# A change to a kernel

A Trainium2 kernel in raw Bass. Each change is traced through the code before it is run; then its result is given, and at the end why.

## The inputs

From the reference program:

~~~python
kernel_name = 'mk_prb_d2_jaxref_r8_741ee9'
~~~

The reference program's inputs, by name, type and shape:

~~~text
L0_attn_x: float32 [4, 1024, 128]
L0_attn_wq: float32 [128, 128]
L0_attn_bq: float32 [128]
L0_attn_wk: float32 [128, 128]
L0_attn_bk: float32 [128]
L0_attn_wv: float32 [128, 128]
L0_attn_bv: float32 [128]
L0_attn_wo: float32 [128, 128]
L0_attn_bo: float32 [128]
L0_ffn_router_w: float32 [7, 128]
L0_ffn_routing_bias: float32 [7]
L0_ffn_sw1: float32 [352, 128]
L0_ffn_sw2: float32 [128, 352]
L0_ffn_sw3: float32 [352, 128]
L0_ffn_ew1: float32 [7, 352, 128]
L0_ffn_ew2: float32 [7, 128, 352]
L0_ffn_ew3: float32 [7, 352, 128]
L1_attn_w_in: float32 [384, 128]
L1_attn_b_in: float32 [384]
L1_attn_w_out: float32 [128, 128]
L1_attn_b_out: float32 [128]
L1_ffn_theta: float32 [128, 128]
L1_ffn_phi: float32 [128, 128]
L1_ffn_theta_noise: float32 [128, 128]
L1_ffn_phi_noise: float32 [128, 128]
~~~

## The kernel

This version passes the check below. Parts that the changes do not touch are left out, as marked.

~~~python
from contextlib import ExitStack
import concourse.bass as bass
import numpy as np
from concourse import mybir
F32 = mybir.dt.float32
BF16 = mybir.dt.bfloat16
I32 = mybir.dt.int32
U32 = mybir.dt.uint32
ALU = mybir.AluOpType
ACT = mybir.ActivationFunctionType
AX = mybir.AxisListType.X
P = 128
# ... lines 13 to 20 left out
E, I = 7, 352
# ... lines 22 to 64 left out
RING = 3
AUX = 3
# ... lines 67 to 90 left out
    before = [piece for places in ROOT_PIECES[:group] for widths in places for piece in widths]
    return ROOT_STEPS * (len(before) + sum(map(len, ROOT_PIECES[group][:place + 1])))
PACKS = {
    "early": {"full": {"wq0": D, "wk0": D, "wv0": D, "blk": 64, "rw": E, "bq0": 1, "bk0": 1},
# ... lines 95 to 98 left out
    "limit": {"full": {"gq1": D, "gk1": D, "heads": D, "hq1": 1, "hk1": 1}},
# ... lines 100 to 113 left out
class Order:
    def __init__(self, full, free, tiles):
        self.full, self.free, self.tiles = full, free, tiles
        self.made, self.turn, self.slot, self.of = [0] * len(full), [0] * len(free), 0, {}
    def again(self):
        new = Order(self.full, self.free, self.tiles)
        new.made, new.turn, new.slot, new.of = list(self.made), list(self.turn), self.slot, dict(self.of)
        return new
    def begin(self, pe, key, slot=None):
        if slot is None:
            slot, self.slot = self.slot, (self.slot + 1) % RING
        if self.turn[slot]:
            pe.wait_ge(self.free[slot], self.turn[slot])
        kind = int(slot == AUX)
        self.made[kind], self.turn[slot] = self.made[kind] + 1, self.turn[slot] + 1
        self.of[key] = (kind, self.made[kind], slot, self.turn[slot])
        return self.tiles[slot]
    def fills(self, key):
        return self.full[self.of[key][0]]
    def filled(self, eng, key):
        kind, made, slot, _ = self.of[key]
        eng.wait_ge(self.full[kind], made)
        return self.tiles[slot]
    def release(self, key):
        return self.free[self.of[key][2]]
    def emptied(self, eng, key):
        _, _, slot, turn = self.of[key]
# ... lines 141 to 145 left out
def build(nc, d):
    with ExitStack() as ctx, ExitStack() as scores_ctx, ExitStack() as room:
        left = lambda n, s, t=F32: ctx.enter_context(nc.sbuf_tensor(n, s, t))
        right = lambda n, s, t=F32: room.enter_context(nc.sbuf_tensor(n, s, t, side="right"))
        sem = lambda n: nc.alloc_semaphore(name=n)
        def packed(pack, alloc):
            out = {}
            for kind, widths in PACKS[pack].items():
                tile, at_col = alloc(f"{pack}_{kind}", [P, sum(widths.values())]), 0
# ... lines 155 to 174 left out
        S = [scores(f"scores{i}", [P, CH * N]) for i in range(GROUP - 1)]
        with ExitStack() as own:
            setup = lambda n, s, t=F32: own.enter_context(nc.sbuf_tensor(n, s, t))
            ang, noise, turns = (setup(n, [P, 2, D]) for n in ("ang", "noise", "turns"))
            limit = packed("limit", setup)
# ... lines 180 to 191 left out
        early = packed("early", right)
# ... lines 193 to 219 left out
        ring = [psum(ctx, f"ring{i}", [P, N]) for i in range(RING)]
# ... lines 221 to 232 left out
        ring_free = [sem(f"ring_free{i}") for i in range(RING + 1)]
# ... lines 234 to 238 left out
        root_first, gram_half, turn_half, q_heads, q_rest, k_heads, squares, sum_heads = (
            sem(n) for n in ("root_first", "gram_half", "turn_half", "q_heads", "q_rest", "k_heads", "squares",
                             "sum_heads"))
# ... lines 242 to 272 left out
        first_order = Order([ring_full, aux_full], ring_free, [*(r[:] for r in ring), aux[:]])
# ... lines 274 to 343 left out
        def pe_project0(pe, o, b, name):
            tile = o.begin(pe, (name + "0", b))
            o.emptied(pe, ("turn0", b))
            for cols in HALVES:
                mm = nc.tensor.matmul(tile[:, cols], early["w" + name + "0"], xt0[:, cols], start=True, stop=True)
            mm.then_inc(ring_full, 1)
        def pe_value0(pe, o, b):
            tile = o.begin(pe, ("v0", b))
            for t in range(NT):
                mm = nc.tensor.matmul(tile[:, t * P:(t + 1) * P], xt0[:, t * P:(t + 1) * P], early["wv0"],
                                      start=True, stop=True)
            mm.then_inc(ring_full, 1)
        def pe_route0(pe, o, b):
            tile = o.begin(pe, ("route0", b))
            for t in range(NT):
                mm = nc.tensor.matmul(tile[:, t * 8:t * 8 + E], xt0[:, t * P:(t + 1) * P], early["rw"],
                                      start=True, stop=True)
            mm.then_inc(ring_full, 1)
        def pe_sums0(pe, o, b):
# ... lines 363 to 365 left out
            for i, cols in enumerate(HALVES[::-1]):
                if b == 0:
                    pe.wait_ge(squares, i + 1)
                nc.tensor.matmul(tile[0:32, cols], early["blk"][:, 0:32], sq[:, cols], start=True, stop=True)
            for i, cols in enumerate(HALVES):
                if b == 0:
                    pe.wait_ge(squares, i + 3)
                mm = nc.tensor.matmul(tile[32:64, cols], early["blk"][:, 32:64], sk[:, cols], start=True, stop=True)
# ... lines 374 to 406 left out
        def dve_keep_k0(dve, o, b):
            tile = o.filled(dve, ("k0", b))
            dve.wait_ge(k_split, b)
            nc.vector.tensor_scalar(kf0[:], tile, early["bk0"], None, ALU.add).then_inc(o.release(("k0", b)), 1)
        def dve_keep_v0(dve, o, b):
            tile = o.filled(dve, ("v0", b))
            dve.wait_ge(v_stored, 16 * b) if b else dve.wait_ge(filled_const, 3)
            for t in range(NT):
                va = nc.vector.tensor_tensor(vt[:, :, t, 0:HD], tile[:, t * P:(t + 1) * P].rearrange("p (h e) -> p h e", e=HD),
                                             early["bv0"].rearrange("p (h e) -> p h e", e=HD), ALU.add)
# ... lines 417 to 447 left out
        def act_first(act, o):
# ... lines 449 to 451 left out
            tile = o.tiles[o.of[("turn0", 0)][2]]
# ... lines 453 to 464 left out
            nc.scalar.activation(sk[:, HALVES[0]], tile[:, HALVES[0]], ACT.Square, bias=early["bk0"]).then_inc(squares, 1)
            act.wait_ge(k_heads, 1)
            nc.scalar.activation(sk[:, HALVES[1]], tile[:, HALVES[1]], ACT.Square, bias=early["bk0"]).then_inc(squares, 1)
# ... lines 468 to 488 left out
        def dve_first(dve, o, chain):
            tile = o.filled(dve, ("k0", 0))
            nc.vector.tensor_scalar(kp0[:, 0, HALVES[1]], tile[:, HALVES[1]], early["bk0"], None, ALU.add
                                    ).then_inc(k_heads, 1)
            dve.wait_ge(squares, 3)
            nc.vector.tensor_scalar(kp0[:, 0, HALVES[0]], tile[:, HALVES[0]], early["bk0"], None, ALU.add
# ... lines 495 to 497 left out
            nc.vector.scalar_tensor_tensor(out=kf0[:], in0=tile, scalar=early["bk0"], in1=kp0[:, 0, :],
# ... lines 499 to 655 left out
        cnt, ranks, run = part(P, TOK, E), part(P, TOK, E), [part(P, TOK, E) for _ in range(2)]
# ... lines 657 to 854 left out
        def dve_keep_up(dve, o, v, between=iter(())):
            for j in range(JOBS):
                for _ in range(CHOOSE_STEPS[j]):
# ... lines 858 to 1272 left out
                        nc.vector.tensor_reduce(top, ring[0][:], axis=AX, op=ALU.max).then_inc(g1_max, 1)
                        eng.wait_ge(g1_max, k + 1)
                        nc.vector.tensor_scalar(neg, top, -SCALE1, None, ALU.mult).then_inc(g1_neg, 1)
                        eng.wait_ge(g1_exp, k + 1)
                    if which == "act":
                        eng.wait_ge(g1_neg, k + 1)
                        if h == 0 and i == 0 and u >= 2:
                            eng.wait_ge(weighed, u - 1)
                        nc.scalar.activation(ring[0][:], ring[0][:], ACT.Exp, scale=SCALE1, bias=neg,
                                             accum_out=den[u % 2][:, h, i:i + 1]).then_inc(g1_exp, 1)
            if which == "dve":
                dve_weigh(eng, u, (0, NT), u + 1, g1_exp, GROUP * NT * (u + 1))
        SUMS_AT = {1: CHG - 1, 2: 8, 3: 8}
        CHOOSE_ROUND, PLACE_ROUND = FIRST_JOBS, FIRST_JOBS + 1
        CHOOSE_STEPS = [3, 1, 1, 1, 1, 1, 1]
        TOKENS_AT = CHG - 4
        DOWN_AT = [range(0, 4), range(4, JOBS), (), ()]
        UP_AT = [(), range(0, 1), range(1, 5), range(5, JOBS)]
        ATT1_ROUND, ADD1_ROUND, TURN1_ROUND = LAST_JOBS + 1, LAST_JOBS + 2, GROUPS - 1
        LAST_VALUES_AT = [3, 3, 4, 5, 6, 8, 9, 10]
        LAST_OUT_AT, LAST_TURN_AT, LAST_DIVIDE_AT = 10, 14, 13
        FTURN_AT, ATURN_AT, AWO_AT, FWO_AT = 10, 18, 26, 36
        ADD_AT, STATS1_AT, NORMAL_AT, TURN1_AT = 31, 47, 57, 68
        Q1_AT, K1_AT, SPLIT1_AT, V1_AT, MIX_AT = 79, 88, (92, 94, 96, 98), 97, (108, 120)
        MAG_HEAD, STORE1_HEAD, STORE_RESULT_HEAD = 2, 12, 6
        WEIGH_LAST_AT = [LAST_GROUP + GROUP * hi for _, hi in LAST_PARTS[:-1]]
        TURN_LAST_AT, KEEP_LAST_AT = [WEIGH_LAST_AT[0] + 4, H * NT - 2], [WEIGH_LAST_AT[0] + 5, H * NT - 4]
        WO_LAST_AT, ADD_LAST_AT = WEIGH_LAST_AT[0] + 8, [H * NT - 6, H * NT - 2]
        def at_once(steps):
            for _ in steps:
                pass
        def pe_prepare1(pe, o, b):
            at_once(pe_turn1(pe, o, b, None))
            for name in "qk":
                at_once(pe_project1(pe, o, b, name, None))
            at_once(pe_value1(pe, o, b, None))
            for i in range(2):
                at_once(pe_mix(pe, o, b, i, None))
        def by_guard(eng, general, fast):
            eng.wait_ge(flag_ready, 1)
            exceeded = eng.value_load(flag[0:1, 0:1], min_val=0, max_val=1)
            with eng.If(exceeded != 0):
                general(eng)
            with eng.Else():
                fast(eng)
        def clear_stacks1(pool):
            for i in range(GROUP):
                nc.gpsimd.memset(stk1[i][:].rearrange("r s t -> r (s t)").bitcast(F32), 0.0).then_inc(zeroed1, 1)
        def count_turns(pool, steps):
            pool.wait_ge(angles_in, 64)
            steps.step(nc.gpsimd.tensor_tensor(ang[:, :, :], ang[:, :, :], noise[:, :, :], ALU.add))
            steps.wait()
            for i, quarter in ((0, 0.25), (1, 0.0)):
                steps.step(nc.gpsimd.tensor_scalar(turns[:, i, :], ang[:, i, :],
                                                   float(1 / (2 * np.pi)), quarter, ALU.mult, ALU.add))
            steps.wait()
            steps.step(nc.gpsimd.tensor_scalar(turns[:, :, :], turns[:, :, :], MAGIC, None, ALU.add))
            steps.wait()
            steps.step(nc.gpsimd.tensor_scalar(turns[:, :, :], turns[:, :, :], MAGIC, None, ALU.subtract))
        def take_turns(pool, steps, size):
            steps.step(nc.gpsimd.tensor_scalar(noise[:, :, :], turns[:, :, :], -size, None, ALU.mult))
            steps.wait()
            steps.step(nc.gpsimd.tensor_tensor(ang[:, :, :], ang[:, :, :], noise[:, :, :], ALU.add))
            steps.wait()
        def reduce_angles(pool, steps):
            take_turns(pool, steps, TWO_PI[2])
            steps.step(nc.gpsimd.tensor_scalar(ang[:, 0, :], ang[:, 0, :], float(np.pi / 2), None, ALU.add))
            steps.wait()
            nc.gpsimd.tensor_scalar(ang[:, :, :], ang[:, :, :], 3.1415925, -3.1415925, ALU.min, ALU.max
                                    ).then_inc(reduced, 1)
        orders = []
        block = ctx.enter_context(nc.Block())
        @block.tensor
        def _(pe):
            o = first_order
            pe.wait_ge(early_in, 16)
            tile = o.begin(pe, ("gram", 0))
            for i, w in enumerate((early["wq0"], early["wk0"], limit["gq1"], limit["gk1"])):
                if i == 2:
                    pe.wait_ge(limit_in, 16)
# ... lines 1353 to 1362 stand in the diff
            tile = o.begin(pe, ("count", 0), AUX)
            pe.wait_ge(held, 2)
            nc.tensor.matmul(tile[0:1, 512:516], ones_col, within[:], start=True, stop=True).then_inc(aux_full, 1)
            pe_sums0(pe, o, 0)
            pe_value0(pe, o, 0)
            pe_route0(pe, o, 0)
            def general(pe):
                o = general_order
                for s in range(CHG):
                    pe_scores0(pe, o, 0, *divmod(s, CH))
                for b in range(1, B):
                    pe_turn0(pe, o, b)
                    for name in "qk":
                        pe_project0(pe, o, b, name)
                    pe_value0(pe, o, b)
                    pe_route0(pe, o, b)
                    pe_sums0(pe, o, b)
                o.all_free(pe)
                general0(pe, "pe")
                pe.wait_ge(g_att, NT * HEADS + 1)
                pe_rank(pe, o)
                for v in range(FIRST_JOBS, LAST_JOBS + 1):
                    pe_tokens(pe, o, v)
                    pe_up(pe, o, v)
                    pe_down(pe, o, v)
                for b in range(B):
                    at_once(pe_turn_att(pe, o, b, None))
                    at_once(pe_project_att(pe, o, b, None))
                    pe_prepare1(pe, o, b)
                o.all_free(pe)
                for u in range(GROUPS):
                    general1(pe, "pe", u)
                pe.wait_ge(g1_exp, HEADS * NT)
                for b in range(B):
                    at_once(pe_turn_end(pe, o, b, None))
                    at_once(pe_project_end(pe, o, b, None))
            def fast(pe):
                o = fast_order
                for r in range(GROUPS):
                    for s in range(CHG):
                        place, j = divmod(s, CH)
                        if r:
                            pe_values0(pe, r - 1, place, j)
                            if j == 3 and place:
                                pe_turn_out0(pe, r - 1, place - 1)
                        pe_scores0(pe, o, r, place, j)
                        if 1 <= r < B and s == SUMS_AT[r]:
                            pe_sums0(pe, o, r)
                        if FIRST_JOBS < r <= LAST_JOBS and s == TOKENS_AT:
                            pe_tokens(pe, o, r)
                    if FIRST_JOBS < r <= LAST_JOBS + 1:
                        pe_down(pe, o, r - 1)
                    if r:
                        pe_turn_out0(pe, r - 1, GROUP - 1)
                    if r < B - 1:
                        pe_turn0(pe, o, r + 1)
                        for name in "qk":
                            pe_project0(pe, o, r + 1, name)
                        pe_value0(pe, o, r + 1)
                        pe_route0(pe, o, r + 1)
                    if r == FIRST_JOBS:
                        pe_tokens(pe, o, r)
                    if FIRST_JOBS <= r <= LAST_JOBS:
                        pe_up(pe, o, r)
                    if r == CHOOSE_ROUND:
                        pe_rank(pe, o)
                    if r == ATT1_ROUND:
                        at_once(pe_turn_att(pe, o, 0, None))
                        at_once(pe_project_att(pe, o, 0, None))
                    if r == TURN1_ROUND:
                        pe_prepare1(pe, o, 0)
                for place in range(GROUP - 1):
                    for j in range(CH):
                        pe_values0(pe, GROUPS - 1, place, j)
                        if j == 3 and place:
                            pe_turn_out0(pe, GROUPS - 1, place - 1)
                for i in range(RING):
                    pe_scores1(pe, o, 0, i)
                pe_turn_out0(pe, GROUPS - 1, GROUP - 2)
                for b in range(B):
                    for s in range(H * NT):
# ... lines 1444 to 1446 left out
                        if b or s >= RING:
# ... lines 1448 to 1450 left out
                        if b:
                            if s == FTURN_AT:
                                turn_end = pe_turn_end(pe, o, b - 1, AUX)
                            if s in (FTURN_AT, FTURN_AT + 2):
                                next(turn_end)
                            if s == FWO_AT:
                                project_end = pe_project_end(pe, o, b - 1, AUX)
                            if FWO_AT <= s < FWO_AT + 5:
                                next(project_end)
                        if b + 1 < B:
                            if s == ATURN_AT:
                                if b == 0:
                                    pe.wait_ge(att_ready, HEADS)
                                turn_att = pe_turn_att(pe, o, b + 1, AUX)
                            if s in (ATURN_AT, ATURN_AT + 2):
                                next(turn_att)
                            if s == AWO_AT:
                                project_att = pe_project_att(pe, o, b + 1, AUX)
                            if AWO_AT <= s < AWO_AT + 5:
                                next(project_att)
                            if s == TURN1_AT:
                                turn = pe_turn1(pe, o, b + 1, AUX)
                            if s in (TURN1_AT, TURN1_AT + 3):
                                next(turn)
                            if s == Q1_AT:
                                project_q = pe_project1(pe, o, b + 1, "q", AUX)
                            if s in (Q1_AT, Q1_AT + 2):
                                next(project_q)
                            if s == K1_AT:
                                project_k = pe_project1(pe, o, b + 1, "k", AUX)
                            if s in (K1_AT, K1_AT + 2):
                                next(project_k)
                            if s == V1_AT:
                                value = pe_value1(pe, o, b + 1, AUX)
                            if V1_AT <= s < V1_AT + 4:
                                next(value)
                            for i, start in enumerate(MIX_AT):
                                if s == start:
                                    mix = pe_mix(pe, o, b + 1, i, AUX)
                                if s in range(start, start + 8, 2):
                                    next(mix)
                        if b == B - 1:
                            for i in range(2):
                                if s == TURN_LAST_AT[i]:
                                    turn_last = pe_turn_last(pe, o, i, AUX)
                                if s in (TURN_LAST_AT[i], TURN_LAST_AT[i] + 1 - i):
                                    next(turn_last)
                            if s == WO_LAST_AT:
                                project_last = pe_project_last(pe, o, 0, AUX)
# ... lines 1500 to 1509 left out
        def _(sp):
            load_first_tokens(sp)
            sp.dma_start(fixed["full"][:], d["fixed_full"]).then_inc(fixed_in, 16)
            load_tokens(sp, first_order, 1)
# ... lines 1514 to 1662 left out
        def _(act):
            act.dma_start(early["full"][:], d["early_full"]).then_inc(early_in, 16)
            act.dma_start(limit["full"][:], d["limit_full"]).then_inc(limit_in, 16)
# ... lines 1666 to 1668 left out
            act_first(act, first_order)
# ... lines 1670 to 1705 left out
        def _(pool):
            rows = early["rows"]
# ... lines 1708 to 1822 left out
        def _(dve):
# ... lines 1824 to 1836 left out
            for i, biases in enumerate((early["full"][:, -2:], limit["full"][:, -2:])):
# ... lines 1838 to 1841 left out
            nc.vector.tensor_scalar(early["wq0"], early["wq0"], -2.0, None, ALU.mult)
            nc.vector.tensor_scalar(bq0s, early["bq0"], -2.0, None, ALU.mult).then_inc(scaled, 1)
# ... lines 1844 to 1847 left out
            tile = first_order.filled(dve, ("gram", 0))
            nc.vector.scalar_tensor_tensor(out=bias_part[:], in0=tile[:, 512:516], scalar=1.0 / 16.0, in1=sizes[:],
                                           op0=ALU.mult, op1=ALU.mult)
            nc.vector.tensor_copy(masked[:], tile[:, 0:4 * P]).then_inc(first_order.release(("gram", 0)), 1)
            first_order.emptied(dve, ("gram", 0))
# ... lines 1853 to 1855 left out
            for i in range(4):
                piece = masked[:, i * P:(i + 1) * P]
                g = nc.vector.scalar_tensor_tensor(out=piece, in0=piece, scalar=1.0, in1=limit["heads"],
# ... lines 1859 to 1869 left out
            dve_first_q(dve, first_order)
            tile = first_order.filled(dve, ("count", 0))
            nc.vector.tensor_reduce(counted_in[:], tile[0:1, 512:516], axis=AX, op=ALU.add
                                    ).then_inc(first_order.release(("count", 0)), 1)
            first_order.emptied(dve, ("count", 0))
# ... lines 1875 to 1877 left out
            dve_first(dve, first_order, chain)
            dve.wait_ge(rows_in, 32)
            dve_keep_v0(dve, first_order, 0)
            dve_keep_route0(dve, first_order, 0)
# ... lines 1882 to 1911 left out
            def general(dve):
# ... lines 1913 to 1923 left out
                for _ in dve_choose(dve, chain):
# ... lines 1925 to 2040 left out
def kernel(L0_attn_x, L0_attn_wq, L0_attn_bq, L0_attn_wk, L0_attn_bk, L0_attn_wv, L0_attn_bv,
# ... lines 2042 to 2062 left out
    arrays = {
        "x": np.asarray(L0_attn_x).reshape(B * N, D),
        "wq0": np.asarray(L0_attn_wq).T, "wk0": np.asarray(L0_attn_wk).T,
# ... lines 2066 to 2082 left out
    arrays["gq1"], arrays["gk1"] = arrays["wq1"], arrays["wk1"]
    arrays["heads"] = np.kron(np.eye(H, dtype=np.float32), np.ones((HD, HD), np.float32))
    arrays["hq1"], arrays["hk1"] = arrays["bq1"], arrays["bk1"]
    for pack, kinds in PACKS.items():
        for kind, widths in kinds.items():
            arrays[f"{pack}_{kind}"] = np.concatenate([arrays.pop(n) for n in widths], axis=1)
# ... lines 2089 to 2104 left out
~~~

## The check

Each version is built for the chip and then run in the instruction-level simulator with its race detector on. The run must end, and the outputs must be finite and agree with the reference within bounds. A version can fail by a data race, a semaphore race, a deadlock, NaN or inf, wrong values, a read of memory that it has not written, or a refusal by the build. The simulator fills memory that was never written with NaN and refuses most reads of bytes that still belong to an earlier tile. The race detector takes semaphore waits and drains, with what follows from them, as order. Queue order serves between TensorE's matmuls and transposes, except in the row-tile case below; on another engine it does not order a compute instruction's write after an earlier compute instruction's read, whatever the distance. It also counts as data races, when nothing orders them, two engines on one PSUM bank and 32-partition quadrant, reads included; two matmuls from different row tiles of one tiling mode into one bank and quadrant; and two Pool instructions in which different Q7 cores both read or both write the same 16 partitions, the cores being counted from each operand's start partition. A wait on an engine's compute instruction covers its earlier compute instructions. Most reads of SBUF or PSUM bytes last written under another tensor's name are refused, padding included.

## Change 1, to the kernel above

~~~diff
--- before.py
+++ after.py
@@ -1353,10 +1353,16 @@
                 mm = nc.tensor.matmul(tile[:, i * P:(i + 1) * P], w, w, start=True, stop=True)
                 if i == 1:
                     mm.then_inc(gram_half, 1)
+            spare = first_order.tiles[AUX]
+            def keep_busy(products):
+                for _ in range(products):
+                    nc.tensor.matmul(spare[:, 0:P], early["wq0"], early["wq0"], start=True, stop=True)
             pe.wait_ge(held, 1)
             nc.tensor.matmul(tile[:, 512:516], limit["heads"], sizes[:], start=True, stop=True).then_inc(ring_full, 1)
+            keep_busy(9)
             pe.wait_ge(fixed_in, 16)
             pe_turn0(pe, o, 0)
+            keep_busy(2)
             pe.wait_ge(scaled, 1)
             pe_project0(pe, o, 0, "q")
             pe_project0(pe, o, 0, "k")
~~~

### Trace

1. The diff has three places.
   - `spare = first_order.tiles[AUX]` and the helper `keep_busy(products)`: each product writes `spare[:, 0:P]` in the aux PSUM tile and reads `early["wq0"]` twice. It has no semaphore.
   - `keep_busy(9)` goes after the `limit["heads"]`/`sizes` matmul, before `pe.wait_ge(fixed_in, 16)`.
   - `keep_busy(2)` goes after `pe_turn0(pe, o, 0)`, before `pe.wait_ge(scaled, 1)`.

2. Helper, index and shape. `AUX = 3`, and `first_order` is built with `[*(r[:] for r in ring), aux[:]]`. The ring has three entries, so index 3 is the aux AP. `spare[:, 0:P]` is 128 fp32 columns, 512 bytes, inside one 2 KiB bank. The operands are the same SBUF slice that the gram loop already passes as `w, w` for i = 0, and the output is PSUM. The operands are legal for TensorE.

3. Does writing the aux tile without `begin` disturb its bookkeeping? `begin` is not called, so `made[1]` and `turn[3]` stay 0. The later `o.begin(pe, ("count", 0), AUX)` finds turn 0 and does not wait. Its matmul writes `tile[0:1, 512:516]`, which starts at byte 2048, the second bank. The eleven products write the first bank. No printed line between them reads aux on another engine. The Trainium skill's PSUM page says matmuls start and complete in program order, so PSUM writes land in issue order. The DVE reader of "count" waits on `aux_full`, whose matmul comes after all eleven. Each product has `start=True`, so no stale partial sum is carried, and no printed line reads the products. The PSUM side closes.

4. Semaphore counts. The products increment nothing. `ring_full` is incremented by the matmul before them, so the gram counts are as before. No wait was removed or moved, so no new cycle of waits arises.

5. Who writes `early["wq0"]`? First the DMA on the ACT queue, `.then_inc(early_in, 16)`. The PE waits `early_in, 16` before its first gram, so the bytes are there. Then DVE rewrites it in place: `nc.vector.tensor_scalar(early["wq0"], early["wq0"], -2.0, None, ALU.mult)`, with the following bq0s instruction carrying `.then_inc(scaled, 1)`.

6. Are the nine products ordered with that in-place write? The old PE readers of the unscaled bytes are gram i = 0, covered by `gram_half` on i = 1, and the scaled reader is `pe_project0(pe, o, 0, "q")` after `pe.wait_ge(scaled, 1)`. The new reads fall between those two points: products 1 to 9 after the `limit` matmul, 10 and 11 after `pe_turn0`. All eleven come before the `scaled` wait.

7. Write after read: could DVE wait for something the PE raises later than the products? On DVE the scaling stands before `first_order.filled(dve, ("gram", 0))`. The gram increment itself precedes product 1. `gram_half` also precedes it. No increment follows the products until those of `pe_turn0` and the projection, and the projection needs `scaled`. Hence DVE has no printed event that covers the products.

8. Read after write: could the PE already know that the scaling is done? Its waits up to product 1 are `early_in`, `limit_in` and `held >= 1`; `fixed_in` and the turn's waits come later. `held` would serve only if its first increment came from DVE after the scaling, or from an instruction that depends on it. The line that increments `held` is left out. What it guards is `sizes`, made from the bias columns looped over just before the scaling, and those columns are not scaled in place. The kernel also keeps a separate `scaled` wait after the `held` wait, which fits `held` arriving before the scaling.

9. Timing of the pair: `gram_half` fires after the second of four grams, so DVE may scale while grams 3 and 4 and the nine products run. A product can read `wq0` half scaled. The result is discarded, so no wrong value follows, but the two accesses of the same SBUF bytes from TensorE and VectorE have no order. The Trainium skill's overview calls unsynchronised concurrent access a real hazard.

10. Weighing: PSUM, semaphores and shapes hold. The unordered access is the reads of `early["wq0"]` by products 1 to 9 against the DVE in-place multiply, and `pe.wait_ge(scaled, 1)` stands too late to cover them. Only an unprinted increment of `held` after the scaling would close it. The forecast is a data race on `early["wq0"]`.

Verdict before the run: it fails with a data race (chance of passing: 27 in 100).

### Result

The version failed with a data race.

~~~text
RaceCondition: Single-core race (core 0)
READ(early_full) without proper synchronization with prior op WRITE(early_full) which is DVE instruction #9, but this READ is only synchronized with DVE instructions through #8.
Prior Instruction I-18647 : DVE TensorScalarPtr wait:S[gram_half]>=1 out=[dt.float32@early_full_set:[[457, 128], [1, 128]]] in=[dt.float32@early_full_set:[[457, 128], [1, 128]], -2] op0=AluOpType.mult reverse0=False op1=AluOpType.bypass reverse1=False apply_transpose=False is_tensor_scalar_addr=False is_scalar_tensor_tensor=False is_tensor_tensor_scan=False negate_second_output=False 
Current Instruction I-60 :  PE Matmult out=[dt.float32@aux_set:[[1024, 128], [1, 128]]] in=[dt.float32@early_full_set:[[457, 128], [1, 128]], dt.float32@early_full_set:[[457, 128], [1, 128]]] start_tensor_calc=True stop_tensor_calc=True tile_size=(128, 128) tile_position=(0, 0) 
~~~

## Trying a fix

Steps 8 to 10 found it: the PE read I-60 of `early_full` (`wq0`) is ordered through DVE #8, not #9, the in-place multiply I-18647. A repair needs unscaled operands; `early["wk0"]` is already loaded and stays allocated, and no wait is needed.

~~~diff
--- before.py
+++ after.py
@@ -1357,5 +1357,5 @@
             def keep_busy(products):
                 for _ in range(products):
-                    nc.tensor.matmul(spare[:, 0:P], early["wq0"], early["wq0"], start=True, stop=True)
+                    nc.tensor.matmul(spare[:, 0:P], early["wk0"], early["wk0"], start=True, stop=True)
             pe.wait_ge(held, 1)
             nc.tensor.matmul(tile[:, 512:516], limit["heads"], sizes[:], start=True, stop=True).then_inc(ring_full, 1)
~~~

All eleven products now read the columns of `wk0`, which no printed line rewrites; gram i = 1 and the k projection read the same bytes, and later projections read them again, so reuse is likely ordered. Shapes, counts and space stay unchanged. The remaining risk is an unprinted write of `wk0`, or an unprinted access to the first aux bank that the first race hid. Both seem unlikely. Chance of passing: 90 in 100.

The patched version read memory that it had not written, or went out of bounds.

~~~text
RuntimeError: Attempt to read data for psum tensor pvb0 (id: 4) accessed memory that's potentially conflicting with
  - aux (line 219, 
~~~

### A second try, on top of the first

The race on `early_full` no longer shows; another fault of change 1 that it hid now does. The message, cut inside its `aux` entry, refuses a read of `pvb0` because its PSUM bytes conflict with `aux`, so the two names share bytes. Before the change, the printed first phase wrote `aux` only at row 0, columns 512 to 515. `spare = first_order.tiles[AUX]` adds all 128 partitions of columns 0 to 127, likely over bytes set earlier, or never written, as `pvb0`. A repair can take a target that the next group overwrites under the same name. After gram takes slot 0, `first_order.slot` names ring slot 1, turn0's; after turn0, likely slot 2, which `pe_project0` overwrites for q. Neither has yet been handed out, unlike the gram tile, which DVE reads.

~~~diff
--- before.py
+++ after.py
@@ -1354,6 +1354,6 @@
                 if i == 1:
                     mm.then_inc(gram_half, 1)
-            spare = first_order.tiles[AUX]
             def keep_busy(products):
+                spare = first_order.tiles[first_order.slot]
                 for _ in range(products):
                     nc.tensor.matmul(spare[:, 0:P], early["wk0"], early["wk0"], start=True, stop=True)
~~~

The products leave `aux` untouched, so its first 128 columns keep their earlier state. Each now writes a ring tile before `begin` hands it out, and TensorE queue order puts the real group after it; readers wait on events of that group. The q projection covers both halves with `start=True`. Counts stay unchanged. The risk is a left-out early access to ring 1 or 2, or another tensor name over their bytes. Chance of passing: 84 in 100.

The patched version passed the check.

The run bears out both edits together: all eleven products stay, and neither `early_full` nor `pvb0` is reported. The patch cures both faults without a new wait; it was not run on a chip. The first try's sentence that a repair needs unscaled operands was too strong: `pe.wait_ge(scaled, 1)` placed before the products would also order their reads after the scaling. That was not run. That slot 1 is `turn0`'s, and that readers wait on the new group's events, rests partly on left-out lines, as does what `pvb0` held before the products.

## Why change 1 failed

What decides the first fault is the checker's rule that a read needs synchronisation with an earlier write of the same bytes by another engine. The Trainium skill's overview likewise calls unsynchronised concurrent access a real hazard. Before the change, the gram loop's read of `wq0` came before `gram_half` and the projection's read came after the `scaled` wait, so no printed read fell between.

The second fault has its own rule: the check refuses most reads of SBUF or PSUM bytes last written under another tensor's name, padding included. A write of discarded values is still a write, and it changes which name owns the bytes.

On a chip a product could read half-scaled weights, but no printed line uses the products as data. The refused read of `pvb0` does take in bytes of the products; whether these reach the outputs depends on left-out lines, so harm to the outputs is not settled; not run.

The trace in hindsight. The forecast of a data race was right. Steps 5 to 7 decided it and hold. Step 8 left open whether `held` carries the scaling; the first message settles that it does not.

Step 3's closing of the PSUM side, and step 10's statement that PSUM holds, did not stand. They looked for readers of `aux` by that name, while `pvb0` shares bytes with it. The race hid this until the first try.

Step 9's claim that no wrong value follows is not settled by the printed lines. It took the products as discarded, but their writes marked bytes that the refused read of `pvb0` covers.

To carry over. When filler matmuls reuse an operand that another engine rewrites in place, check that each new read is ordered with that write: either before the increment the writer waits on, or after a wait that covers the write, as the wait for `scaled` does through the instruction after it. Check the filler's output as well: it must overwrite nothing that is still needed, and its bytes must be written again before a later read, under the name that the read uses. Where tensors share bytes, look for readers under every name.
